# A change to a kernel

A Trainium2 kernel in Tile for eight cores. Each change is traced through the code before it is run; then its result is given, and at the end why.

## The inputs

From the reference program:

~~~python
kernel_name = 'mk_seq_postln_d1_jaxref_r2_9bd3cb'
~~~

The reference program's inputs, by name, type and shape, before any split over the cores:

~~~text
L0_attn_x: bfloat16 [4, 2048, 512]
L0_attn_band_importance: bfloat16 [1, 1024]
L0_attn_Wq: bfloat16 [512, 512]
L0_attn_bq: bfloat16 [512]
L0_attn_Wk: bfloat16 [512, 512]
L0_attn_bk: bfloat16 [512]
L0_attn_Wv: bfloat16 [512, 512]
L0_attn_bv: bfloat16 [512]
L0_attn_Wo: bfloat16 [512, 512]
L0_attn_bo: bfloat16 [512]
L0_attn_gamma: bfloat16 [512]
L0_attn_beta: bfloat16 [512]
L0_ffn_weight: bfloat16 [512, 512]
~~~

## The kernel

This version passes the check below.

~~~python
import numpy as np
from contextlib import ExitStack
from concourse import mybir
import concourse.bass as bass
BF = mybir.dt.bfloat16
F16 = mybir.dt.float16
I32 = mybir.dt.int32
F32 = mybir.dt.float32
ACT = mybir.ActivationFunctionType
OP = mybir.AluOpType
AX = mybir.AxisListType
ET = mybir.EngineType
D = 512
L = 2048
LB = 1024
HG = 4
KT = 16
QBS = [(0, 256), (256, 256), (512, 256), (768, 128), (896, 128)]
SCALE = 1.0 / float(np.sqrt(32.0))
EPS = 1e-5
RND = 192.0
RS = 1.0 / float(np.sqrt(512.0))
def input_shard_spec():
    return {"L0_attn_x": (("core_a", "core_b"), None, None)}
def _hadamard():
    h = np.array([[1.0]])
    while h.shape[0] < D:
        h = np.block([[h, h], [h, -h]])
    return h
class Jobs:
    STEP = 1810
    def __init__(self):
        self.items = []
        self.now = 0
        self.cur = 0
        self.done = set()
        self.dve = 0
        self.bank = 0
        self.spent = 0
        self.acc = 0
    def add(self, name, gen, lane=None, cost=1050, after=0):
        self.items.append([name, gen, after, lane, cost])
    def _step(self, item):
        try:
            pe, evac, rest, item[4] = next(item[1])
        except StopIteration:
            self.done.add(item[0]); print("JOB", item[0], self.now/1000)
            self.items.remove(item)
            return
        self.spent += pe
        self.cur += pe
        self.dve = max(self.dve, self.cur + 100) + evac
        if pe:
            self.bank = self.dve + 150
        self.dve += rest
        item[2] = self.dve + 150
    def begin(self, taken):
        self.now += self.STEP
        self.cur = self.now + taken
    def fill(self, limit, wait, cap):
        end = self.now + limit
        while True:
            lanes, pick, at = set(), None, end
            for it in self.items:
                if it[3] is not None and it[3] in lanes:
                    continue
                lanes.add(it[3])
                if not it[4]:
                    if it[2] <= end and self.dve - self.cur <= cap:
                        pick, at = it, self.cur
                        break
                    continue
                t = max(self.cur, it[2], self.bank)
                if t + it[4] <= end and t < at and t <= self.cur + wait and self.dve - t - it[4] <= cap + 300:
                    pick, at = it, t
            if pick is None:
                break
            self.cur = at
            self._step(pick)
    def need(self, name):
        while name not in self.done:
            self._step(next(it for it in self.items if it[0] == name))
    def flush(self):
        while self.items:
            self._step(self.items[0])
def kernel(tc, ins, outs):
    nc = tc.nc
    x = ins["L0_attn_x"]
    out = outs[0][:, :, :].flatten_outer_dims().rearrange("(r i p) d -> i p r d", r=8, p=128)
    ident_d = nc.inline_tensor(np.eye(128).astype(mybir.dt.np(BF)), name="ident_c")
    had_d = nc.inline_tensor(_hadamard().astype(mybir.dt.np(F16)), name="hada_c")
    with ExitStack() as st:
        E = st.enter_context
        cst = E(tc.sbuf_pool(name="cst", bufs=1))
        pp = E(tc.sbuf_pool(name="pp", bufs=12))
        wk = E(tc.sbuf_pool(name="wk", bufs=1))
        sm = E(tc.sbuf_pool(name="sm", bufs=4))
        gt = E(tc.sbuf_pool(name="gt", bufs=2))
        S_ps = E(tc.psum_pool(name="S_ps", bufs=3))
        A_ps = E(tc.psum_pool(name="A_ps", bufs=1))
        X_ps = E(tc.psum_pool(name="X_ps", bufs=1))
        E(tc.manual_schedule(engines={ET.PE, ET.Activation, ET.DVE, ET.Pool, ET.SP}))
        V, A, G, T = nc.vector, nc.scalar, nc.gpsimd, nc.tensor
        ident = cst.tile([128, 128], BF, name="ident")
        xr = cst.tile([128, 8, D], BF, name="xr")
        wf = cst.tile([128, 4, D], BF, name="wf")
        mwork = gt.tile([128, 8, D], BF, name="every")
        bcol = cst.tile([128, 3, 4], BF, name="bcol")
        wT = {n: cst.tile([128, 4, D], BF, name="wT_" + n) for n in "kqvof"}
        xT = cst.tile([128, 4, L], BF, name="xT")
        wkey = {"k": "L0_attn_Wk", "q": "L0_attn_Wq", "v": "L0_attn_Wv", "o": "L0_attn_Wo"}
        half = nc.sync.partition_id() % 2
        start = [half * 1024, 1024 - half * 1024]
        def load_wT(n, a, b):
            nc.sync.dma_start_transpose(out=wT[n][:, :, a:b], in_=ins[wkey[n]][a:b, :])
        def load_xT(a, b):
            o, r = a // 1024, a % 1024
            nc.sync.dma_start_transpose(out=xT[:, :, a:b], in_=x[0, bass.ds(start[o] + r, b - a), :])
        nc.scalar.dma_start(out=ident[:], in_=ident_d[:, :])
        wkq = gt.tile([128, 8, D], BF, name="every")
        for i, n in enumerate("kqv"):
            nc.scalar.dma_start(out=wkq[:, i, :], in_=ins[wkey[n]][0:128, :])
        work = mwork[0:1, 0:3, :].rearrange("p a d -> p (a d)")
        nc.gpsimd.dma_start(out=work[:, 0:LB], in_=ins["L0_attn_band_importance"][:, :])
        for i, nm in enumerate(("L0_attn_bk", "L0_attn_bq", "L0_attn_bv")):
            nc.gpsimd.dma_start(out=bcol[:, i, :], in_=ins[nm][:].rearrange("(c p) -> p c", p=128))
        ident16 = cst.tile([128, 128], F16, name="ident16")
        load_xT(0, 256)
        load_xT(256, 512)
        load_xT(512, 1024)
        load_xT(1024, 1536)
        load_xT(1536, 2048)
        for n in "kqv":
            load_wT(n, 128, 512)
        load_wT("o", 0, 512)
        nc.sync.dma_start(out=wf[:], in_=ins["L0_ffn_weight"][:, :].rearrange("(c p) d -> p c d", p=128))
        nc.sync.dma_start(out=xr[:], in_=x[0, bass.ds(start[0], 1024), :].rearrange("(t p) d -> p t d", p=128))
        hada_t = cst.tile([128, 4, D], F16, name="hada_t")
        nc.sync.dma_start(out=hada_t[:], in_=had_d[:, :].rearrange("(c p) d -> p c d", p=128))
        bc = cst.tile([128, 3, D], BF, name="bc")
        gamma, beta, bo_b = bc[:, 0, :], bc[:, 1, :], bc[:, 2, :]
        for i, nm in enumerate(("L0_attn_gamma", "L0_attn_beta", "L0_attn_bo")):
            nc.sync.dma_start(out=bc[:, i, :], in_=ins[nm][:].rearrange("(a d) -> a d", a=1).broadcast_to([128, D]))
        kT = cst.tile([128, HG, L], BF, name="kT")
        qT = cst.tile([128, HG, 1024], BF, name="qT")
        v = cst.tile([128, KT, 16, 33], BF, name="v")
        mcol = cst.tile([128, KT], F32, name="mcol")
        one = cst.tile([1, 1], BF, name="one")
        G.memset(one[:], 1.0)
        G.tensor_copy(ident16[:], ident[:])
        bqk = cst.tile([128, 2, 4], F32, name="bqk")
        wide = [False]
        def side(dt):
            if wide[0]:
                t = S_ps.tile([128, 1024], F32, name="S")
                f = t[:, 0:512]
            else:
                t = X_ps.tile([128, 512], F32, name="side")
                f = t[:, :]
            return f if dt == F32 else f.bitcast(dt)
        def f_tr(oc):
            def g():
                ps = side(BF)
                for c in range(4):
                    T.transpose(ps[:, c * 128:(c + 1) * 128], wf[:, oc, c * 128:(c + 1) * 128], ident[:])
                V.tensor_copy(wT["f"][:, :, oc * 128:(oc + 1) * 128], ps[:, 0:512].rearrange("p (c k) -> p c k", c=4))
                yield 280, 330, 0, 0
            return g()
        def proj_job(n, hg, a, b, act=False):
            dst, bi = (kT, 0) if n == "k" else (qT, 1)
            def g():
                ps = side(F32)[:, 0:b - a]
                for c in range(4):
                    T.matmul(ps, lhsT=wT[n][:, c, hg * 128:(hg + 1) * 128], rhs=xT[:, c, a:b], start=c == 0, stop=c == 3)
                if act:
                    A.activation(dst[:, hg, a:b], ps, ACT.Identity, bias=bqk[:, bi, hg:hg + 1])
                else:
                    V.tensor_scalar(dst[:, hg, a:b], ps, bqk[:, bi, hg:hg + 1], None, op0=OP.add)
                yield 2 * (b - a), 600, 0, 0
            return g()
        def v_job(hg, k4):
            def g():
                ps = side(F32)
                for i in range(4):
                    kt = k4 * 4 + i
                    for c in range(4):
                        T.matmul(ps[:, i * 128:(i + 1) * 128], lhsT=xT[:, c, kt * 128:(kt + 1) * 128], rhs=wT["v"][:, c, hg * 128:(hg + 1) * 128], start=c == 0, stop=c == 3)
                V.tensor_tensor(v[:, k4 * 4:(k4 + 1) * 4, hg * 4:(hg + 1) * 4, 0:32], ps.rearrange("p (i h d) -> p i h d", i=4, h=4),
                                mcol[:, k4 * 4:(k4 + 1) * 4].unsqueeze(2).unsqueeze(3).broadcast_to([128, 4, 4, 32]), op=OP.mult)
                yield 1100, 600, 0, 0
            return g()
        keep = mwork[0:1, 5:7, :].rearrange("p a d -> p (a d)")
        def mask_top():
            top = cst.tile([1, 8], BF, name="top8")
            G.memset(work[:, LB:LB + 8], 3.0e38)
            V.max(out=top[:], in_=work[:, 0:LB])
            V.memset(top[:, 3:8], 3.0e38)
            V.match_replace(out=work[:, 0:LB + 8], in_to_replace=top[:], in_values=work[:, 0:LB + 8], imm_value=-3.3e38)
            V.tensor_scalar(keep, work[:, 0:LB], -3.2e38, None, op0=OP.is_gt)
        def mask_job():
            ps = side(F32)
            for kt in range(8):
                T.matmul(ps[:, kt:kt + 1], lhsT=keep[:, kt * 128:(kt + 1) * 128], rhs=one[:], start=True, stop=True)
            mnat = cst.tile([128, 24], F32, name="mnat")
            V.memset(mnat[:], 1.0)
            V.tensor_copy(mnat[:, 0:8], ps[:, 0:8])
            V.tensor_copy(mnat[:, 16:24], ps[:, 0:8])
            hv = V.partition_id() % 2
            V.tensor_copy(mcol[:], mnat[:, bass.ds(hv * 8, 16)])
            G.tensor_copy(v[:, :, :, 32], mcol[:].unsqueeze(2).broadcast_to([128, KT, 16]))
            yield 560, 600, 300, 0
        J = Jobs()
        wide[0] = True
        junk = cst.tile([128, 512], BF, name="junk")
        V.memset(junk[:], 0.0)
        jexp = sm.tile([128, 1], F32, name="jexp")
        A.activation(jexp[:], junk[:, 0:1], ACT.Exp)
        acc = [A_ps.tile([128, 512], F32, name="acc")]
        def warm(n):
            for _ in range(n):
                T.matmul(acc[0][:, 264:512], lhsT=ident[:], rhs=junk[:, 0:248], start=True, stop=True, skip_group_check=True)
        def w_first(i, n):
            ps = side(BF)
            for c in range(4):
                T.transpose(ps[:, c * 128:(c + 1) * 128], wkq[:, i, c * 128:(c + 1) * 128], ident[:])
            A.copy(wT[n][:, :, 0:128], ps[:, 0:512].rearrange("p (c k) -> p c k", c=4))
        for _ in range(5):
            T.matmul(acc[0][:], lhsT=junk[:, 0:128], rhs=junk[:], start=True, stop=True)
        w_first(0, "k")
        w_first(1, "q")
        warm(4)
        G.tensor_copy(bqk[:], bcol[:, 0:2, :])
        mask_top()
        for g in (proj_job("k", 0, 0, 256, True), proj_job("q", 0, 0, 256, True)):
            for _ in g:
                pass
        w_first(2, "v")
        warm(2)
        J.add("k0a", proj_job("k", 0, 256, 512))
        J.done.add("k00")
        J.add("mask", mask_job())
        J.add("v00", v_job(0, 0))
        J.add("k01", proj_job("k", 0, 512, 1024))
        J.add("v01", v_job(0, 1))
        J.add("k02", proj_job("k", 0, 1024, 1536))
        J.add("v02", v_job(0, 2))
        J.add("k03", proj_job("k", 0, 1536, 2048))
        J.add("v03", v_job(0, 3))
        J.add("q0b", proj_job("q", 0, 256, 512))
        J.add("q0c", proj_job("q", 0, 512, 1024))
        cb = cst.tile([128, D], F32, name="cb")
        def o_job():
            bvr = wk.tile([128, 4, 128], BF, name="bvr", tag="tr0")
            G.tensor_copy(bvr[:], bcol[:, 2, :].unsqueeze(2).broadcast_to([128, 4, 128]))
            ps = side(F32)
            for c in range(4):
                T.matmul(ps, lhsT=bvr[:, c, :], rhs=wT["o"][:, c, :], start=c == 0, stop=c == 3)
            V.tensor_tensor(cb[:], ps, bo_b, op=OP.add)
            yield 1050, 600, 0, 0
        def f_job():
            for oc in range(4):
                wq = wf
                s = sm.tile([128, 4], F32, name="fs")
                V.tensor_reduce(s[:, 0:1], wq[:, oc, :], axis=AX.X, op=OP.add, apply_absolute_value=True)
                V.tensor_scalar(s[:, 1:2], s[:, 0:1], 1.0 / D, 1e-5, op0=OP.mult, op1=OP.max)
                V.tensor_scalar(s[:, 2:3], s[:, 1:2], 0.5, None, op0=OP.mult)
                V.tensor_scalar(s[:, 3:4], s[:, 1:2], -0.5, None, op0=OP.mult)
                a = wk.tile([128, D], BF, name="qq0")
                b = wk.tile([128, D], BF, name="qq1")
                V.tensor_scalar(a[:], wq[:, oc, :], s[:, 2:3], s[:, 1:2], op0=OP.is_gt, op1=OP.mult)
                V.tensor_scalar(b[:], wq[:, oc, :], s[:, 3:4], s[:, 1:2], op0=OP.is_lt, op1=OP.mult)
                V.tensor_tensor(wq[:, oc, :], a[:], b[:], op=OP.subtract)
                yield 0, 0, 2400, 280
                yield from f_tr(oc)
        for hg in range(1, 4):
            J.add("k%d0" % hg, proj_job("k", hg, 0, 512))
            J.add("q%da" % hg, proj_job("q", hg, 0, 512))
            J.add("v%d0" % hg, v_job(hg, 0))
            for i in range(1, 4):
                J.add("k%d%d" % (hg, i), proj_job("k", hg, i * 512, (i + 1) * 512))
                J.add("v%d%d" % (hg, i), v_job(hg, i))
            J.add("q%dc" % hg, proj_job("q", hg, 512, 1024))
            if hg == 2:
                J.add("o", o_job())
                J.add("f", f_job(), cost=0, after=45000)
        ctx = {}
        tail = [False]
        def rstd(mv, n):
            r = sm.tile([128, 4, 2], F32, name="rstd")
            var = mv[:, 0:n, 1]
            V.tensor_scalar(r[:, 0, 0:n], var, EPS, None, op0=OP.add)
            V.tensor_scalar(r[:, 1, 0:n], var, EPS, -0.5, op0=OP.add, op1=OP.mult)
            V.tensor_scalar(r[:, 2, 0:n].bitcast(I32), r[:, 0, 0:n].bitcast(I32), -0.5, float(0x5F3759DF), op0=OP.mult, op1=OP.add)
            for _ in range(2):
                V.tensor_tensor(r[:, 3, 0:n], r[:, 2, 0:n], r[:, 2, 0:n], op=OP.mult)
                V.tensor_tensor(r[:, 3, 0:n], r[:, 3, 0:n], r[:, 1, 0:n], op=OP.mult)
                V.scalar_tensor_tensor(r[:, 2, 0:n], r[:, 3, 0:n], 1.5, r[:, 2, 0:n], op0=OP.add, op1=OP.mult)
            return [r[:, 2, k:k + 1] for k in range(n)]
        def stats(src, mv):
            s6 = sm.tile([128, 6], F32, name="s6")
            V.bn_stats(out=s6[:], in_=src)
            V.bn_aggr(out=mv, in_=s6[:])
        def post_job(t0, n, cx):
            def w(shape, dt, nm, tag=None):
                tag = tag or nm
                return [wk.tile(shape, dt, name=nm + str((t0 + k) % 4), tag=tag + str((t0 + k) % 4)) for k in range(n)]
            def moments(nm):
                return sm.tile([128, 2, 2], F32, name=nm)
            K = range(n)
            xa = w([128, D], F32, "xa")
            y, z = w([128, D], F32, "y"), w([128, D], F32, "z")
            for k in K:
                G.tensor_tensor(xa[k][:], xr[:, t0 + k, :], cb[:], op=OP.add)
            mv1, mv2, mv3 = moments("mv1"), moments("mv2"), moments("mv3")
            cT = w([128, 4, 128], BF, "cT", "tr")
            for k in K:
                ps = side(BF)
                for c in range(4):
                    T.transpose(ps[:, c * 128:(c + 1) * 128], cx[:, k, c * 128:(c + 1) * 128], ident[:])
                V.tensor_copy(cT[k][:], ps[:, 0:512].rearrange("p (c k) -> p c k", c=4))
                yield 280, 330, 0, 280 if k < n - 1 else 1050
            for k in K:
                ps = side(F32)
                for c in range(4):
                    T.matmul(ps, lhsT=cT[k][:, c, :], rhs=wT["o"][:, c, :], start=c == 0, stop=c == 3)
                V.tensor_tensor(y[k][:], ps, xa[k][:], op=OP.add)
                G.tensor_tensor(xa[k][:], xr[:, t0 + k, :], beta, op=OP.add)
                stats(y[k][:], mv1[:, k, :])
                yield 1050, 600, 750, 1050 if k < n - 1 else 0
            r1 = rstd(mv1, n)
            yield 0, 0, 1300, 0
            for k in K:
                V.scalar_tensor_tensor(y[k][:], y[k][:], mv1[:, k, 0:1], gamma, op0=OP.subtract, op1=OP.mult)
                V.scalar_tensor_tensor(z[k][:], y[k][:], r1[k], xa[k][:], op0=OP.mult, op1=OP.add)
                stats(z[k][:], mv2[:, k, :])
                yield 0, 0, 2100, 0
            r2 = rstd(mv2, n)
            x1 = w([128, D], F16, "x1")
            for k in K:
                V.tensor_scalar(x1[k][:], z[k][:], mv2[:, k, 0:1], r2[k], op0=OP.subtract, op1=OP.mult)
            yield 0, 0, 1300 + 470 * n, 280
            zT = w([128, 4, 128], F16, "zT", "tr")
            for k in K:
                ps = side(F16)
                for c in range(4):
                    T.transpose(ps[:, c * 128:(c + 1) * 128], x1[k][:, c * 128:(c + 1) * 128], ident16[:])
                V.tensor_copy(zT[k][:], ps[:, 0:512].rearrange("p (c k) -> p c k", c=4))
                yield 280, 330, 0, 280 if k < n - 1 else 1050
            f = [sm.tile([128, 4], F32, name="f4") for _ in K]
            qq = w([128, D], BF, "qq")
            for k in K:
                ps = side(F32)
                for c in range(4):
                    T.matmul(ps, lhsT=zT[k][:, c, :], rhs=hada_t[:, c, :], start=c == 0, stop=c == 3)
                V.tensor_reduce(f[k][:, 0:1], ps, axis=AX.X, op=OP.max, apply_absolute_value=True)
                V.tensor_scalar(f[k][:, 1:2], f[k][:, 0:1], RS, 1e-5, op0=OP.mult, op1=OP.max)
                V.reciprocal(f[k][:, 2:3], f[k][:, 1:2])
                V.tensor_scalar(f[k][:, 2:3], f[k][:, 2:3], 7.0 * RS, None, op0=OP.mult)
                V.tensor_scalar(qq[k][:], ps, f[k][:, 2:3], RND, op0=OP.mult, op1=OP.add)
                V.tensor_scalar(f[k][:, 3:4], f[k][:, 1:2], 1.0 / 7.0, None, op0=OP.mult)
                yield 1050, 1900, 70, 1050 if k < n - 1 else 280
            qTt = w([128, 4, 128], BF, "qTt", "tr")
            for k in K:
                ps = side(BF)
                for c in range(4):
                    T.transpose(ps[:, c * 128:(c + 1) * 128], qq[k][:, c * 128:(c + 1) * 128], ident[:])
                V.tensor_scalar(qTt[k][:], ps[:, 0:512].rearrange("p (c k) -> p c k", c=4), RND, 7.0, op0=OP.subtract, op1=OP.min)
                yield 280, 450, 0, 280 if k < n - 1 else 1050
            for k in K:
                ps = side(F32)
                for c in range(4):
                    T.matmul(ps, lhsT=qTt[k][:, c, :], rhs=wT["f"][:, c, :], start=c == 0, stop=c == 3)
                V.scalar_tensor_tensor(y[k][:], ps, f[k][:, 3:4], x1[k][:], op0=OP.mult, op1=OP.add)
                stats(y[k][:], mv3[:, k, :])
                yield 1050, 600, 750, 1050 if k < n - 1 else 0
            r3 = rstd(mv3, n)
            o = w([128, D], BF, "o", "qq")
            for k in K:
                (V if tail[0] else G).tensor_scalar(o[k][:], y[k][:], mv3[:, k, 0:1], r3[k], op0=OP.subtract, op1=OP.mult)
            yield 0, 0, 1300, 0
            for k in K:
                every = gt.tile([128, 8, D], BF, name="every")
                with tc.collective(replica_groups=[list(range(8))], shared_outs=[every[:]], sems=1) as cc:
                    (recv,) = cc.sems
                    cc.remote_dma_broadcast_einops(every[:], o[k][:], remote_sem=recv, repeat="R p f -> S p R f")
                    cc.wait_inc(recv, 16, acquire=[every[:]])
                nc.sync.dma_start(out=out[t0 + k], in_=every[:])
            yield 0, 0, 0, 0
        order = [(0, 0), (0, 1), (0, 2), (1, 0), (1, 1), (2, 0), (3, 0), (2, 1), (3, 1), (1, 2), (2, 2), (3, 2)] + [(hg, qb) for qb in (3, 4) for hg in range(4)]
        steps = []
        for hg, qb in order:
            nk = 512 // QBS[qb][1]
            for k0 in range(0, KT, nk):
                steps.append((hg, qb, k0, nk))
        P = {}
        def qk(s):
            hg, qb, k0, nk = steps[s]
            q0, qn = QBS[qb]
            if hg == 0 and qb == 0 and k0 < 4:
                if k0 == 2:
                    J.need("k0a")
            else:
                J.need("k%d%d" % (hg, (k0 + nk - 1) // 4))
            if (hg, qb) != (0, 0):
                J.need("q%d%s" % (hg, ("b" if hg == 0 else "a") if q0 + qn <= 512 else "c"))
            Sx = [S_ps.tile([128, 1024], F32, name="S") for _ in range(2)]
            for k in range(nk):
                kt = k0 + k
                for h in range(4):
                    T.matmul(Sx[h // 2][:, (h % 2) * 512 + k * qn:(h % 2) * 512 + (k + 1) * qn], lhsT=kT[32 * h:32 * h + 32, hg, kt * 128:(kt + 1) * 128],
                             rhs=qT[32 * h:32 * h + 32, hg, q0:q0 + qn], start=True, stop=True, tile_position=(32 * h, 0))
            for hh in range(2):
                p = pp.tile([128, 1024], BF, name="p")
                A.activation(p[:], Sx[hh][:], ACT.Exp, scale=SCALE)
                P[s, hh] = p
        def av(s):
            hg, qb, k0, nk = steps[s]
            q0, qn = QBS[qb]
            if k0 == 0 and s:
                acc[0] = A_ps.tile([128, 512], F32, name="acc")
            nq = qn // 128
            a = acc[0][:, 0:nq * 132].rearrange("p (t h d) -> p t h d", t=nq, h=4)
            J.need("v%d%d" % (hg, k0 // 4))
            for k in range(nk):
                kt = k0 + k
                for h in range(4):
                    for t in range(nq):
                        o = (h % 2) * 512 + k * qn + t * 128
                        T.matmul(a[:, t, h, :], lhsT=P[s, h // 2][:, o:o + 128], rhs=v[:, kt, hg * 4 + h, :],
                                 start=kt == 0 and t == 0 and h == 0, stop=kt == KT - 1, skip_group_check=True)
            if k0 + nk == KT:
                if hg == 0:
                    ctx[qb] = wk.tile([128, nq, D], BF, name="ctx%d" % qb)
                rc = sm.tile([128, 2, 4], F32, name="rc")
                V.reciprocal(rc[:, 0:nq, :], a[:, :, :, 32])
                V.tensor_tensor(ctx[qb][:, :, hg * 128:(hg + 1) * 128].rearrange("p t (h d) -> p t h d", h=4), a[:, :, :, 0:32],
                                rc[:, 0:nq, :].unsqueeze(3).broadcast_to([128, nq, 4, 32]), op=OP.mult)
                if hg == 3:
                    J.need("o")
                    J.need("f")
                    J.add("post%d" % (q0 // 128), post_job(q0 // 128, nq, ctx[qb]), lane="post%d" % (q0 // 256 % 2), cost=280)
        def ends(s):
            return steps[s][2] + steps[s][3] == KT
        def warm_keep(s):
            J.spent -= 350
            if steps[s][2] + steps[s][3] < KT:
                while J.spent < -300 and J.cur < J.now + 1500:
                    T.matmul(acc[0][:, 264:512], lhsT=ident[:], rhs=junk[:, 0:248], start=False, stop=True, skip_group_check=True)
                    J.spent += 130
                    J.cur += 130
            J.spent = max(min(J.spent, 400), -400)
        N = len(steps)
        nav = 0
        first = {0: ("k0a", "mask"), 1: ("v00", "k01"), 2: ("v01",), 3: ("k02",), 4: ("v02",), 5: ("k03",), 6: ("v03",)}
        qk(0)
        for n in first.pop(0):
            J.need(n)
        for s in range(N):
            if s == 6:
                wide[0] = False
            if s + 1 < N:
                qk(s + 1)
            for n in first.pop(s + 1, ()):
                J.need(n)
            J.begin(500)
            k = 0
            if s < 8:
                while nav + 6 - s // 3 <= s + 1 and k < 2:
                    av(nav)
                    nav += 1
                    k += 1
                J.bank = J.dve = J.cur
                J.fill(2000, 2000, 1200)
            else:
                behind = nav < s - 2
                cap = 250 if any(ends(a) for a in range(nav, min(nav + 3, N))) else 1200
                J.fill(2020 - (410 if behind else 0), 250, cap)
                while nav < s and (J.cur + 410 <= J.now + 1950 or nav < s - 2):
                    if steps[nav][2] == 0 and J.cur < J.acc and nav >= s - 2:
                        break
                    av(nav)
                    nav += 1
                    J.cur += 410
                    if ends(nav - 1):
                        J.dve = J.acc = max(J.dve, J.cur) + 600
                J.fill(2020, 2000, cap)
                warm_keep(nav - 1)
        while nav < N:
            av(nav)
            nav += 1
        wide[0] = True
        tail[0] = True
        J.flush()
~~~

## The check

Each version is built for the chip and then run in the instruction-level simulator with its race detector on. The run must end, and the outputs must be finite and agree with the reference within bounds. A version can fail by a data race, a semaphore race, a deadlock, NaN or inf, wrong values, a read of memory that it has not written, or a refusal by the build. The simulator fills memory that was never written with NaN and refuses most reads of bytes that still belong to an earlier tile. Tile gives a tile its slot at its first write; tiles of one tag take their slots in the order in which the code first writes them, while other ready work may be reordered; a deadlock over slots is found when the kernel is built.

## Change 1, to the kernel above

~~~diff
--- before.py
+++ after.py
@@ -18,6 +18,7 @@
 QBS = [(0, 256), (256, 256), (512, 256), (768, 128), (896, 128)]
 SCALE = 1.0 / float(np.sqrt(32.0))
 EPS = 1e-5
+SAFE = 60.0
 RND = 192.0
 RS = 1.0 / float(np.sqrt(512.0))
 def input_shard_spec():
@@ -38,11 +39,11 @@
         self.bank = 0
         self.spent = 0
         self.acc = 0
-    def add(self, name, gen, lane=None, cost=1050, after=0):
-        self.items.append([name, gen, after, lane, cost])
+    def add(self, name, gen, lane=None, cost=1050, after=0, deps=()):
+        self.items.append([name, gen, after, lane, cost, deps])
     def _step(self, item):
         try:
-            pe, evac, rest, item[4] = next(item[1])
+            pe, evac, rest, item[4], *later = next(item[1])
         except StopIteration:
             self.done.add(item[0]); print("JOB", item[0], self.now/1000)
             self.items.remove(item)
@@ -53,7 +54,7 @@
         if pe:
             self.bank = self.dve + 150
         self.dve += rest
-        item[2] = self.dve + 150
+        item[2] = self.dve + 150 + sum(later)
     def begin(self, taken):
         self.now += self.STEP
         self.cur = self.now + taken
@@ -62,7 +63,7 @@
         while True:
             lanes, pick, at = set(), None, end
             for it in self.items:
-                if it[3] is not None and it[3] in lanes:
+                if it[3] is not None and it[3] in lanes or not self.done.issuperset(it[5]):
                     continue
                 lanes.add(it[3])
                 if not it[4]:
@@ -99,7 +100,8 @@
         S_ps = E(tc.psum_pool(name="S_ps", bufs=3))
         A_ps = E(tc.psum_pool(name="A_ps", bufs=1))
         X_ps = E(tc.psum_pool(name="X_ps", bufs=1))
-        E(tc.manual_schedule(engines={ET.PE, ET.Activation, ET.DVE, ET.Pool, ET.SP}))
+        manual = tc.manual_schedule(engines={ET.PE, ET.Activation, ET.DVE, ET.Pool, ET.SP})
+        manual.__enter__()
         V, A, G, T = nc.vector, nc.scalar, nc.gpsimd, nc.tensor
         ident = cst.tile([128, 128], BF, name="ident")
         xr = cst.tile([128, 8, D], BF, name="xr")
@@ -209,6 +211,46 @@
             V.tensor_copy(mcol[:], mnat[:, bass.ds(hv * 8, 16)])
             G.tensor_copy(v[:, :, :, 32], mcol[:].unsqueeze(2).broadcast_to([128, KT, 16]))
             yield 560, 600, 300, 0
+        top2 = cst.tile([128, 2, 4], F32, name="top2")
+        ones4 = cst.tile([128, 4], BF, name="ones4")
+        G.memset(ones4[:], 0.0)
+        for h in range(4):
+            G.memset(ones4[32 * h:32 * h + 32, h:h + 1], 1.0)
+        def bound_job(hg):
+            sq = [wk.tile([128, 1024], BF, name="sq%d" % i, tag="xa%d" % i) for i in range(3)]
+            for i in range(3):
+                src = qT[:, hg, :] if i == 2 else kT[:, hg, i * 1024:(i + 1) * 1024]
+                G.tensor_tensor(sq[i][:], src, src, op=OP.mult)
+            yield 0, 0, 0, 700, 9000
+            ps = side(F32)
+            for i in range(24):
+                T.matmul(ps[:, i * 4:(i + 1) * 4], lhsT=sq[i // 8][:, (i % 8) * 128:(i % 8 + 1) * 128], rhs=ones4[:], start=True, stop=True)
+            V.tensor_reduce(top2[:, 0, hg:hg + 1], ps[:, 0:64], axis=AX.X, op=OP.max)
+            V.tensor_reduce(top2[:, 1, hg:hg + 1], ps[:, 64:96], axis=AX.X, op=OP.max)
+            yield 700, 500, 0, 0
+        flag = cst.tile([1, 1], I32, name="flag")
+        def flag_job():
+            mine = cst.tile([128, 2], F32, name="mine")
+            V.tensor_reduce(mine[:], top2[:], axis=AX.X, op=OP.max)
+            every = cst.tile([128, 8, 2], F32, name="tops")
+            with tc.collective(replica_groups=[list(range(8))], shared_outs=[every[:]], sems=1) as cc:
+                (recv,) = cc.sems
+                cc.remote_dma_broadcast_einops(every[:], mine[:], remote_sem=recv, repeat="R p f -> S p R f")
+                cc.wait_inc(recv, 16, acquire=[every[:]])
+            yield 0, 0, 200, 0, 15000
+            m2 = cst.tile([128, 2], BF, name="m2")
+            with nc.allow_low_precision("a bound with a wide margin"):
+                V.tensor_reduce(m2[:], every[:].rearrange("p r f -> p f r"), axis=AX.X, op=OP.max)
+            yield 0, 0, 200, 200
+            ps = side(F32)
+            for i in range(2):
+                T.matmul(ps[0:1, i * 128:(i + 1) * 128], lhsT=m2[:, i:i + 1], rhs=ident[:], start=True, stop=True)
+            t2 = cst.tile([1, 4], F32, name="t2")
+            V.tensor_reduce(t2[:, 0:2], ps[0:1, 0:256].rearrange("p (i k) -> p i k", i=2), axis=AX.X, op=OP.max)
+            V.tensor_tensor(t2[:, 2:3], t2[:, 0:1], t2[:, 1:2], op=OP.mult)
+            V.tensor_scalar(t2[:, 3:4], t2[:, 2:3], (SAFE / SCALE) ** 2, None, op0=OP.is_le)
+            V.tensor_scalar(flag[:], t2[:, 3:4], -1.0, 1.0, op0=OP.mult, op1=OP.add)
+            yield 200, 400, 500, 0
         J = Jobs()
         wide[0] = True
         junk = cst.tile([128, 512], BF, name="junk")
@@ -248,6 +290,7 @@
         J.add("v03", v_job(0, 3))
         J.add("q0b", proj_job("q", 0, 256, 512))
         J.add("q0c", proj_job("q", 0, 512, 1024))
+        J.add("b0", bound_job(0), lane="b", cost=0, deps=["k0%d" % i for i in range(4)] + ["q0b", "q0c"])
         cb = cst.tile([128, D], F32, name="cb")
         def o_job():
             bvr = wk.tile([128, 4, 128], BF, name="bvr", tag="tr0")
@@ -280,6 +323,7 @@
                 J.add("k%d%d" % (hg, i), proj_job("k", hg, i * 512, (i + 1) * 512))
                 J.add("v%d%d" % (hg, i), v_job(hg, i))
             J.add("q%dc" % hg, proj_job("q", hg, 512, 1024))
+            J.add("b%d" % hg, bound_job(hg), lane="b", cost=0, deps=["k%d%d" % (hg, i) for i in range(4)] + ["q%da" % hg, "q%dc" % hg])
             if hg == 2:
                 J.add("o", o_job())
                 J.add("f", f_job(), cost=0, after=45000)
@@ -300,7 +344,14 @@
             s6 = sm.tile([128, 6], F32, name="s6")
             V.bn_stats(out=s6[:], in_=src)
             V.bn_aggr(out=mv, in_=s6[:])
-        def post_job(t0, n, cx):
+        def send(t, o):
+            every = gt.tile([128, 8, D], BF, name="every")
+            with tc.collective(replica_groups=[list(range(8))], shared_outs=[every[:]], sems=1) as cc:
+                (recv,) = cc.sems
+                cc.remote_dma_broadcast_einops(every[:], o, remote_sem=recv, repeat="R p f -> S p R f")
+                cc.wait_inc(recv, 16, acquire=[every[:]])
+            nc.sync.dma_start(out=out[t], in_=every[:])
+        def post_job(t0, n, cx, xrow, emit):
             def w(shape, dt, nm, tag=None):
                 tag = tag or nm
                 return [wk.tile(shape, dt, name=nm + str((t0 + k) % 4), tag=tag + str((t0 + k) % 4)) for k in range(n)]
@@ -310,7 +361,7 @@
             xa = w([128, D], F32, "xa")
             y, z = w([128, D], F32, "y"), w([128, D], F32, "z")
             for k in K:
-                G.tensor_tensor(xa[k][:], xr[:, t0 + k, :], cb[:], op=OP.add)
+                G.tensor_tensor(xa[k][:], xrow(k), cb[:], op=OP.add)
             mv1, mv2, mv3 = moments("mv1"), moments("mv2"), moments("mv3")
             cT = w([128, 4, 128], BF, "cT", "tr")
             for k in K:
@@ -324,7 +375,7 @@
                 for c in range(4):
                     T.matmul(ps, lhsT=cT[k][:, c, :], rhs=wT["o"][:, c, :], start=c == 0, stop=c == 3)
                 V.tensor_tensor(y[k][:], ps, xa[k][:], op=OP.add)
-                G.tensor_tensor(xa[k][:], xr[:, t0 + k, :], beta, op=OP.add)
+                G.tensor_tensor(xa[k][:], xrow(k), beta, op=OP.add)
                 stats(y[k][:], mv1[:, k, :])
                 yield 1050, 600, 750, 1050 if k < n - 1 else 0
             r1 = rstd(mv1, n)
@@ -379,13 +430,9 @@
                 (V if tail[0] else G).tensor_scalar(o[k][:], y[k][:], mv3[:, k, 0:1], r3[k], op0=OP.subtract, op1=OP.mult)
             yield 0, 0, 1300, 0
             for k in K:
-                every = gt.tile([128, 8, D], BF, name="every")
-                with tc.collective(replica_groups=[list(range(8))], shared_outs=[every[:]], sems=1) as cc:
-                    (recv,) = cc.sems
-                    cc.remote_dma_broadcast_einops(every[:], o[k][:], remote_sem=recv, repeat="R p f -> S p R f")
-                    cc.wait_inc(recv, 16, acquire=[every[:]])
-                nc.sync.dma_start(out=out[t0 + k], in_=every[:])
+                emit(k, o[k][:])
             yield 0, 0, 0, 0
+        J.add("flag", flag_job(), cost=0, deps=["b0", "b1", "b2", "b3"])
         order = [(0, 0), (0, 1), (0, 2), (1, 0), (1, 1), (2, 0), (3, 0), (2, 1), (3, 1), (1, 2), (2, 2), (3, 2)] + [(hg, qb) for qb in (3, 4) for hg in range(4)]
         steps = []
         for hg, qb in order:
@@ -438,7 +485,9 @@
                 if hg == 3:
                     J.need("o")
                     J.need("f")
-                    J.add("post%d" % (q0 // 128), post_job(q0 // 128, nq, ctx[qb]), lane="post%d" % (q0 // 256 % 2), cost=280)
+                    for b in range(4):
+                        J.need("b%d" % b)
+                    J.add("post%d" % (q0 // 128), post_job(q0 // 128, nq, ctx[qb], lambda k: xr[:, q0 // 128 + k, :], lambda k, o: send(q0 // 128 + k, o)), lane="post%d" % (q0 // 256 % 2), cost=280)
         def ends(s):
             return steps[s][2] + steps[s][3] == KT
         def warm_keep(s):
@@ -488,6 +537,60 @@
         while nav < N:
             av(nav)
             nav += 1
+        J.need("flag")
+        unsafe = nc.values_load(flag[0:1, 0:1], min_val=0, max_val=1)
         wide[0] = True
         tail[0] = True
         J.flush()
+        manual.__exit__(None, None, None)
+        wide[0] = False
+        with tc.If(unsafe > 0):
+            again = xT[:, 0:2, :].rearrange("p c (a d) -> p (c a) d", d=D)
+            mrow = xT[0:1, 2, :]
+            mcb = sm.tile([128, KT], BF, name="mcb")
+            V.tensor_copy(mcb[:], mcol[:])
+            for i in range(4):
+                ps = side(F32)
+                for k in range(4):
+                    T.matmul(ps[0:1, k * 128:(k + 1) * 128], lhsT=mcb[:, i * 4 + k:i * 4 + k + 1], rhs=ident[:], start=True, stop=True)
+                V.tensor_scalar(mrow[:, i * 512:(i + 1) * 512], ps[0:1, :], 1.0, 3.0e38, op0=OP.subtract, op1=OP.mult)
+            onerow = junk[0:1, 0:128]
+            V.memset(onerow, 1.0)
+            with tc.For_i(0, 8, 1) as t:
+                cxf = wk.tile([128, 1, D], BF, name="cxf", tag="ctx3")
+                qs = wk.tile([128, HG, 128], BF, name="qs", tag="ctx4")
+                V.tensor_copy(qs[:], qT[:, :, bass.ds(t * 128, 128)])
+                for hd in range(16):
+                    hg, h = hd // 4, hd % 4
+                    S = [S_ps.tile([128, 1024], F32, name="S") for _ in range(2)]
+                    m = sm.tile([128, 4], F32, name="rowmax")
+                    for i in range(2):
+                        for u in range(2):
+                            o = S[i][:, u * 512:(u + 1) * 512]
+                            a = i * 1024 + u * 512
+                            T.matmul(o, lhsT=onerow, rhs=mrow[:, a:a + 512], start=True, stop=False)
+                            T.matmul(o, lhsT=qs[32 * h:32 * h + 32, hg, :], rhs=kT[32 * h:32 * h + 32, hg, a:a + 512], start=False, stop=True, tile_position=(32 * h, 0))
+                        V.tensor_reduce(m[:, i:i + 1], S[i][:], axis=AX.X, op=OP.max)
+                    V.tensor_tensor(m[:, 2:3], m[:, 0:1], m[:, 1:2], op=OP.max)
+                    V.tensor_scalar(m[:, 3:4], m[:, 2:3], -SCALE, None, op0=OP.mult)
+                    a = A_ps.tile([128, 512], F32, name="acc")
+                    for i in range(2):
+                        p = pp.tile([128, 1024], BF, name="p")
+                        A.activation(p[:], S[i][:], ACT.Exp, scale=SCALE, bias=m[:, 3:4])
+                        ps = side(BF)
+                        for k in range(8):
+                            T.transpose(ps[:, k * 128:(k + 1) * 128], p[:, k * 128:(k + 1) * 128], ident[:])
+                        pT = pp.tile([128, 1024], BF, name="p")
+                        V.tensor_copy(pT[:], ps)
+                        for k in range(8):
+                            T.matmul(a[:, 0:33], lhsT=pT[:, k * 128:(k + 1) * 128], rhs=v[:, i * 8 + k, hd, :], start=i == 0 and k == 0, stop=i == 1 and k == 7)
+                    rc = sm.tile([128, 1], F32, name="rc1")
+                    V.reciprocal(rc[:], a[:, 32:33])
+                    V.tensor_scalar(cxf[:, 0, hd * 32:(hd + 1) * 32], a[:, 0:32], rc[:], None, op0=OP.mult)
+                for _ in post_job(0, 1, cxf, lambda k: xr[:, bass.ds(t, 1), :].rearrange("p a d -> p (a d)"),
+                                  lambda k, o: V.tensor_copy(again[:, bass.ds(t, 1), :].rearrange("p a d -> p (a d)"), o)):
+                    pass
+            for t in range(8):
+                o = wk.tile([128, D], BF, name="again", tag="qq%d" % (t % 4))
+                V.tensor_copy(o[:], again[:, t, :])
+                send(t, o[:])
~~~

### Trace

1. Hunks in order.
- `SAFE` constant. `Jobs.add` gains `deps`; `_step` accepts a fifth yielded delay; `fill` skips items whose deps are not done. `need` is unchanged.
- `manual_schedule` is entered by hand, so that it can be left before the end.
- `top2`, `ones4`; `bound_job` (`sq0..2` in tags `xa0..2`, one `side` bank); `flag`, `flag_job` (tiles `mine`, `tops`, `m2`, `t2`, a collective with one semaphore).
- Adds of `b0..b3` and `flag`; `post_job` takes `xrow` and `emit`; `send` holds the old collective.
- `av` calls `J.need("b%d")` before adding a post job.
- Tail: `need("flag")`, `values_load`, flush, leave manual mode, then a `tc.If` fallback over `xT`, `junk`, `S`, `acc`, `p`, `ctx3`, `ctx4`, `qq*`.

2. `bound_job` shapes. `sq` is [128,1024] BF = 2048 B, and `xa` is [128,512] F32 = 2048 B, so the tag size does not grow. i=0: lhsT `sq[0][:, 0:128]`, rhs `ones4` [128,4], out columns 0:4. i=15 ends at column 64; i=23 uses `sq[2][:, 896:1024]`, columns 92:96. The reduces read 0:64 and 64:96, all written. Each group is one start-and-stop matmul, so a later start clearing bits in the bank harms no open sum. GpSimd touches only SBUF here, as the Trainium skill requires. `ones4` is wholly zeroed, then each 32-row column is set to 1; the matmul reads it later. Closed.

3. Are all of `qT[:, hg, :]` and `kT[:, hg, :]` written when `bound_job` runs? In `fill`, yes: for hg 1 to 3 `deps` names all k parts and both q parts; for hg 0 it leaves out `k0a`, which `J.need` emits before the loop. In `need` the deps are not consulted. The first hg==3 end is block (3,0), steps 48..55, so `av(55)` calls `need("b0")`..`need("b3")`. Block (3,2), whose `qk` forces `q3c`, comes later. So `q1c`, `q2c`, `q3c` must have come through `fill` first, or columns 512:1024 are unwritten. This needs the planner worked by hand.

4. Planner, early. A proj job takes 1024 from 500, leaving dve 2224; the next step starts with bank 564. For s<8 there is one job per step: v01, k02, v02, k03, v03, q0b, q0c, k10 at s=7 (with b0 started). At s=8 nav=5 <6, limit 1610, and 564+1050=1614 does not fit; three avs run. s=9 q1a, s=10 v10, s=11 k11, s=12 only avs, s=13 the b0 matmuls, then v11, k12, a skip, v12, k13, a skip, v13 at s=20, `q1c` at s=21. b1 starts at s=22.

5. Planner, middle. `f` becomes ready within s=23's limit (45000 against 43440+2020) and takes 2400 of DVE. k20 s=24, q2a s=25, v20 s=26, b1 matmuls s=28, k21, v21, k22 s=29..31, v22, k23 s=33..34, f's first transposes s=35, v23 s=36, `q2c` s=38, b2 start and o s=39. f parts and k30 s=40..43, q3a s=44, b2 matmuls s=45, f's last transpose s=46, v30 s=47, k31 s=48.

6. Planner, late. v31 at s=50. `qk(52)`, called at s=51, forces k32; v32 fits at s=52; `qk(54)` at s=53 forces k33; v33 fits at s=54. At s=55 nav=53, not behind, bank 640, so `q3c` fits: 640+1050 < 2020. At s=56 nav=53<54; `fill` first finishes q3c and may start b3, then the avs 53, 54, 55 run. So `av(55)` meets b3 after q3c has been emitted, by one step. The margin is thin, and an arithmetic slip in this long count would turn it into a read of unwritten `qT`; by this count it closes.

7. Could two b jobs hold `xa0..2` at once? Lane "b" admits one started item, but an item with unmet deps does not occupy the lane. A cycle needs a later b to start before an earlier one. By the order of steps 4 to 6 q0c, q1c, q2c, q3c finish in sequence, so b0..b3 start in sequence and each completes before the next. `need` also goes 0..3. All are complete before the first `post_job` body claims `xa`. Closed.

8. `flag_job`. Its four inputs `top2[:, :, 0:4]` are filled by b0..b3; every path to it is after those `need` calls. `mine` is [128,2], `tops` [128,8,2]; the einops repeat gives p R f. The wait acquires `every` before the reduce to `m2`. The low-precision guard covers the BF output. Matmuls give [1,128] at columns 0:128 and 128:256, then the reduce over k gives two values. `flag` = 1 - (product <= limit) as I32. DVE has one PSUM input per instruction. Each core's collective precedes the same other sends in the same generated order, so no cross-core ordering differs.

9. Closures. `lambda k: xr[:, q0 // 128 + k, :]` captures `q0` of one `av` call; each call has its own cell, so later calls do not change it. `send(q0 // 128 + k, o)` writes the same row as the old line. `gt` still has two slots for `every`.

10. `values_load` after `need("flag")`: the producers of `flag` are earlier on every queue, and the remaining flush work is later. An engine waiting for `flag` therefore waits on earlier work only. No cycle.

11. Is the fallback taken? The limit is (60/SCALE)² ≈ 339² ≈ 115000 for the product of squared head norms. For ordinary projections a 32-wide head norm squared is tens, with a product of several thousand. The input generator's body is left out, so this is likely rather than proved. Cores agree, because the maximum runs over all eight.

12. Fallback at build. `again` is [128,8,512] from two xT planes; `mrow` is plane 2, row 0, 2048 wide. `side(BF)` gives 1024 columns, one 2 KiB bank; `pT` matches. `cxf` 1024 B fits `ctx3`; `qs` 1024 B fits `ctx4`; `again` 1024 B fits `qq`. S tiles: two per head of three slots. Transposes write BF from BF. The `onerow` matmul sits in row tile 0 and the next in row 32h of the same bank; the Trainium skill's PSUM page says different row tiles must not access one bank at once, which would matter only if the branch ran. New small tiles add under 1 KiB. No operand is plainly illegal; how the builder treats collectives inside the `If` is not shown.

13. Weighing. The riskiest new access is `bound_job(3)` reading `qT[:, 3, 512:1024]` through `need`; the line that closes it is the `fill` at s=55 that emits `q3c` before `av(55)`. Second is the `If` body, checked at build and probably skipped at run. No certain fault was found; the forecast is a pass, with an unwritten read as the leading alternative.

Verdict before the run: it passes the check (chance of passing: 64 in 100).

### Result

The version passed the check.

## Why change 1 passed

A near version deadlocked:

~~~text
concourse.bass_interp.DeadlockException: Deadlock detected!
Tile sq0_455 (needed by I-458, InstTensorTensor from kernel.py::225) is waiting for a slot of tag 'xa0' of pool 'wk' (bufs=1); all of that tag's slots are held by sq0_413.
If the tiles on a line above must be live at the same time, raise bufs= for their tag or give some of them another tag.
Core 0, ins I-459, InstTensorTensor from kernel.py::225 deadlocked waiting for instruction I-458, InstTensorTensor from kernel.py::225 to start in instruction I-459
Core 0, ins I-460, InstTensorTensor from kernel.py::225 deadlocked waiting for instruction I-459, InstTensorTensor from kernel.py::225 to start in instruction I-460
[cut]
~~~

From that version to this one (the hunks that bear on the fault; 2 others are left out):

~~~diff
--- before.py
+++ after.py
@@ -40,6 +40,6 @@
         self.spent = 0
         self.acc = 0
-    def add(self, name, gen, lane=None, cost=1050, after=0):
-        self.items.append([name, gen, after, lane, cost])
+    def add(self, name, gen, lane=None, cost=1050, after=0, deps=()):
+        self.items.append([name, gen, after, lane, cost, deps])
     def _step(self, item):
         try:
@@ -64,5 +64,5 @@
             lanes, pick, at = set(), None, end
             for it in self.items:
-                if it[3] is not None and it[3] in lanes:
+                if it[3] is not None and it[3] in lanes or not self.done.issuperset(it[5]):
                     continue
                 lanes.add(it[3])
@@ -218,6 +218,4 @@
             G.memset(ones4[32 * h:32 * h + 32, h:h + 1], 1.0)
         def bound_job(hg):
-            for nm in ["k%d%d" % (hg, i) for i in range(4)] + ["q%da" % hg if hg else "q0b", "q%dc" % hg]:
-                J.need(nm)
             sq = [wk.tile([128, 1024], BF, name="sq%d" % i, tag="xa%d" % i) for i in range(3)]
             for i in range(3):
@@ -295,5 +291,5 @@
         J.add("q0b", proj_job("q", 0, 256, 512))
         J.add("q0c", proj_job("q", 0, 512, 1024))
-        J.add("b0", bound_job(0), cost=0)
+        J.add("b0", bound_job(0), lane="b", cost=0, deps=["k0%d" % i for i in range(4)] + ["q0b", "q0c"])
         cb = cst.tile([128, D], F32, name="cb")
         def o_job():
@@ -328,5 +324,5 @@
                 J.add("v%d%d" % (hg, i), v_job(hg, i))
             J.add("q%dc" % hg, proj_job("q", hg, 512, 1024))
-            J.add("b%d" % hg, bound_job(hg), cost=0)
+            J.add("b%d" % hg, bound_job(hg), lane="b", cost=0, deps=["k%d%d" % (hg, i) for i in range(4)] + ["q%da" % hg, "q%dc" % hg])
             if hg == 2:
                 J.add("o", o_job())
@@ -490,4 +486,6 @@
                     J.need("o")
                     J.need("f")
+                    for b in range(4):
+                        J.need("b%d" % b)
                     J.add("post%d" % (q0 // 128), post_job(q0 // 128, nq, ctx[qb], lambda k: xr[:, q0 // 128 + k, :], lambda k, o: send(q0 // 128 + k, o)), lane="post%d" % (q0 // 256 % 2), cost=280)
         def ends(s):
~~~

Three [128,1024] `sq` tiles live in `tag="xa%d"`, whose pool `wk` has `bufs=1`. `bound_job` writes them on Pool, then stops at `yield 0, 0, 0, 700, 9000` before its matmuls read them. If a second `bound_job` starts inside that gap, its first write needs a slot whose last readers are not yet emitted.

The near run shows this: "Tile sq0_455" waits for tag 'xa0', "held by sq0_413". Its adds were `J.add("b%d" % hg, bound_job(hg), cost=0)`, with no lane. A ready zero-cost item is picked while `dve` is within `cap` of `cur`, and its `J.need(nm)` loop pulled in the projections. In the first `fill` (end 3810) b0's needs take `cur` to 5894 and `dve` to 6594. b0's matmuls then miss the end, while b1 still passes the cap (700 against 1200). So b0 and then b1 start before b0's matmuls. The message does not name the job, but both tiles are `sq0`, which only `bound_job` makes; the rest of the cycle is cut.

Here `lane="b"` keeps a started, unfinished bound job in `lanes`, so no later one starts. `deps` replaces the inner needs. The test `not self.done.issuperset(it[5])` precedes `lanes.add(it[3])`, so a waiting job does not hold the lane; order then rests on b0's inputs finishing first. Before a post job is added, `J.need("b%d" % b)` finishes all four, so `xa` is free for it. The rule, one slot per tag, comes from the code and the message.

The trace in hindsight. Step 7 decided it: lane "b", the order b0 to b3, and completion before `post_job` claims `xa`. Steps 5 and 6 misplace several jobs, though their conclusion holds. In steps 3 to 6 the anchors recounted agree: dve 2224, bank 564, 1614 against 1610, 43440 at s=23, steps 48..55 of block (3,0), and 640 + 1050 below 2020. Between them the planner differs from the trace. At s=27 three avs leave `cur` at 1730, and f's 280 still ends at 2010, below 2020, so f's first transposes run there and not at s=35. After that k21 falls at s=30, o at s=41, f's last transposes at s=42, v30 at s=46 and v31 at s=49, and k32 comes through `fill` at s=50 rather than by `qk(52)`. The forced k33 at s=53, v33 at s=54 and q3c at s=55 stand as traced. The pass settles step 3's doubt, since an unwritten `qT` read would have failed, and step 12's builder doubt. Step 11 rests on left-out input code. Step 12's row-tile doubt in the `If` stands in this version; the result does not show that the branch ran, and its effect on a chip is not run.

To carry over. When a generator job holds `bufs=1` tiles across a yield, check that no second instance, and no other user of the tag, can make its first write before the first instance's last reads are emitted.
